# First aggregation and hidden-layer pass re-pipelined per slot across the vector, scalar and tensor engines, with an earlier start and a shorter statistics tail

A Trainium2 kernel in raw Bass, reviewed for correctness before it was run.

## The reference

~~~python
import numpy as np
import jax
import jax.numpy as jnp
def _softmax(x, axis=-1):
    return jax.nn.softmax(x, axis=axis)
def _gelu(x):
    return jax.nn.gelu(x, approximate=True)
def _silu(x):
    return jax.nn.silu(x)
def _sigmoid(x):
    return jax.nn.sigmoid(x)
def _layernorm(x, axis=-1, eps=1e-05):
    m = jnp.mean(x, axis=axis, keepdims=True)
    v = jnp.var(x, axis=axis, keepdims=True)
    return (x - m) / jnp.sqrt(v + eps)
def _scatter_add(tgt, idx, src, axis=0):
    return tgt.at[idx].add(src)
def _segment_sum(src, seg, n):
    return jax.ops.segment_sum(src, seg, n)
kernel_name = 'mk_adj_resnorm_d4_adj_r2_0cf339'
def setup_inputs(seed: int=0):
    np.random.seed(seed)
    _w = jnp.asarray
    def _rec_inputs():
        import jax
        import jax.numpy as jnp
        _gk = jax.random.key(seed)
        x = -0.0003929 + 0.9999 * jax.random.normal(jax.random.fold_in(_gk, 1), (32, 256, 128), jnp.float32)
        _a = jax.random.bernoulli(jax.random.fold_in(_gk, 2), 0.0078125, (256, 256))
        _a = jnp.logical_or(_a, jnp.swapaxes(_a, -1, -2))
        _a = jnp.logical_or(_a, jnp.eye(256, dtype=bool))
        _af = _a.astype(jnp.float32)
        _af = _af * jax.random.uniform(jax.random.fold_in(_gk, 3), (256, 256), jnp.float32, 0.05, 1)
        adj = _af
        return (x, adj)
    x, adj = _rec_inputs()
    def _L0_gnn_setup():
        import jax, jax.numpy as jnp
        import numpy as np
        EPS = 1e-05
        def _batchnorm(x, gamma, beta):
            mu = jnp.mean(x, axis=0)
            var = jnp.var(x, axis=0)
            return (x - mu) * jax.lax.rsqrt(var + EPS) * gamma + beta
        key = jax.random.key(seed)
        ks = jax.random.split(key, 4)
        b, n, d, h, o = (32, 1024, 128, 256, 128)
        features = jax.random.normal(ks[0], (b, n, d), dtype=jnp.float32)
        A = jax.random.uniform(ks[1], (n, n), dtype=jnp.float32)
        lim1 = float(np.sqrt(6.0 / (d + h)))
        W1 = jax.random.uniform(ks[2], (h, d), minval=-lim1, maxval=lim1, dtype=jnp.float32)
        b1 = jnp.zeros((h,), jnp.float32)
        lim2 = float(np.sqrt(6.0 / (h + o)))
        W2 = jax.random.uniform(ks[3], (o, h), minval=-lim2, maxval=lim2, dtype=jnp.float32)
        b2 = jnp.zeros((o,), jnp.float32)
        g1 = jnp.ones((h,), jnp.float32)
        be1 = jnp.zeros((h,), jnp.float32)
        g2 = jnp.ones((o,), jnp.float32)
        be2 = jnp.zeros((o,), jnp.float32)
        return {'features': features, 'A': A, 'W1': W1, 'b1': b1, 'g1': g1, 'be1': be1, 'W2': W2, 'b2': b2, 'g2': g2, 'be2': be2}
    _L0_gnn_all = _L0_gnn_setup()
    _L0_gnn_in = {k: v for k, v in _L0_gnn_all.items() if k in ('W1', 'b1', 'g1', 'be1', 'W2', 'b2', 'g2', 'be2')}
    del _L0_gnn_all
    def _L1_gnn_setup():
        import jax, jax.numpy as jnp
        import numpy as np
        BT, N, D, HEADS, E = (512, 64, 128, 4, 256)
        LRELU_SLOPE = 0.2
        EPS = 1e-08
        key = jax.random.key(seed)
        ks = jax.random.split(key, 8)
        d = D
        return {'H': jax.random.normal(ks[0], (BT, N, d), jnp.float32), 'W_lin': jax.random.normal(ks[1], (d, d), jnp.float32) / np.sqrt(d).astype(np.float32), 'W_val': jax.random.normal(ks[2], (d, d), jnp.float32) / np.sqrt(d).astype(np.float32), 'a': jax.random.normal(ks[3], (HEADS, d // HEADS), jnp.float32), 'W_out': jax.random.normal(ks[4], (d, d), jnp.float32) / np.sqrt(d).astype(np.float32), 'A0': jax.random.uniform(ks[5], (N, N), jnp.float32), 'src': jax.random.randint(ks[6], (E,), 0, N, jnp.int32), 'dst': jax.random.randint(ks[7], (E,), 0, N, jnp.int32)}
    _L1_gnn_all = _L1_gnn_setup()
    _L1_gnn_in = {k: v for k, v in _L1_gnn_all.items() if k in ('W_lin', 'W_val', 'a', 'W_out', 'src', 'dst')}
    del _L1_gnn_all
    def _L2_gnn_setup():
        import jax, jax.numpy as jnp
        import numpy as np
        N = 2048
        NFEAT, NHID, NCLASS = (128, 256, 128)
        B = 4
        def _slconv(x, adj, S, W):
            support = jnp.einsum('bnf,fh->bnh', x, W)
            weighting = adj * S
            return jnp.einsum('nm,bmh->bnh', weighting, support)
        key = jax.random.key(seed)
        ks = jax.random.split(key, 6)
        x = jax.random.normal(ks[0], (B, N, NFEAT), dtype=jnp.float32)
        adj = jax.random.uniform(ks[1], (N, N), dtype=jnp.float32)
        S = jnp.ones((N, N), dtype=jnp.float32)
        W1 = jax.random.normal(ks[2], (NFEAT, NHID), dtype=jnp.float32) / np.sqrt(NFEAT)
        W2 = jax.random.normal(ks[3], (NHID, 2 * NHID), dtype=jnp.float32) / np.sqrt(NHID)
        W3 = jax.random.normal(ks[4], (2 * NHID, NCLASS), dtype=jnp.float32) / np.sqrt(2 * NHID)
        return {'x': x, 'adj': adj, 'S': S, 'W1': W1, 'W2': W2, 'W3': W3}
    _L2_gnn_all = _L2_gnn_setup()
    _L2_gnn_in = {k: v for k, v in _L2_gnn_all.items() if k in ('W1', 'W2', 'W3')}
    del _L2_gnn_all
    def _L3_gnn_setup():
        import jax, jax.numpy as jnp
        import numpy as np
        ALPHA = 0.2
        key = jax.random.key(seed)
        k1, k2, k3, k4 = jax.random.split(key, 4)
        B, N, Fin, Fout = (8, 1024, 128, 128)
        h = jax.random.normal(k1, (B, N, Fin), dtype=jnp.float32)
        adj = jax.random.randint(k2, (N, N), 0, 2).astype(jnp.float32)
        adj = jnp.maximum(adj, jnp.eye(N, dtype=jnp.float32))
        def xavier(k, shape, gain=1.414):
            fan_in, fan_out = (shape[0], shape[1])
            a = gain * np.sqrt(6.0 / (fan_in + fan_out))
            return jax.random.uniform(k, shape, dtype=jnp.float32, minval=-a, maxval=a)
        W = xavier(k3, (Fin, Fout))
        a = xavier(k4, (2 * Fout, 1))
        return {'h': h, 'adj_matrix': adj, 'W': W, 'a': a}
    _L3_gnn_all = _L3_gnn_setup()
    _L3_gnn_in = {k: v for k, v in _L3_gnn_all.items() if k in ('W', 'a')}
    del _L3_gnn_all
    return {'x': x, 'adj': adj, 'L0_gnn_W1': _L0_gnn_in['W1'], 'L0_gnn_b1': _L0_gnn_in['b1'], 'L0_gnn_g1': _L0_gnn_in['g1'], 'L0_gnn_be1': _L0_gnn_in['be1'], 'L0_gnn_W2': _L0_gnn_in['W2'], 'L0_gnn_b2': _L0_gnn_in['b2'], 'L0_gnn_g2': _L0_gnn_in['g2'], 'L0_gnn_be2': _L0_gnn_in['be2'], 'L1_gnn_W_lin': _L1_gnn_in['W_lin'], 'L1_gnn_W_val': _L1_gnn_in['W_val'], 'L1_gnn_a': _L1_gnn_in['a'], 'L1_gnn_W_out': _L1_gnn_in['W_out'], 'L1_gnn_src': _L1_gnn_in['src'], 'L1_gnn_dst': _L1_gnn_in['dst'], 'L2_gnn_W1': _L2_gnn_in['W1'], 'L2_gnn_W2': _L2_gnn_in['W2'], 'L2_gnn_W3': _L2_gnn_in['W3'], 'L3_gnn_W': _L3_gnn_in['W'], 'L3_gnn_a': _L3_gnn_in['a']}
def reference(x, adj, L0_gnn_W1, L0_gnn_b1, L0_gnn_g1, L0_gnn_be1, L0_gnn_W2, L0_gnn_b2, L0_gnn_g2, L0_gnn_be2, L1_gnn_W_lin, L1_gnn_W_val, L1_gnn_a, L1_gnn_W_out, L1_gnn_src, L1_gnn_dst, L2_gnn_W1, L2_gnn_W2, L2_gnn_W3, L3_gnn_W, L3_gnn_a):
    import jax
    import jax.numpy as jnp
    def _L0_gnn_ref(features, A, W1, b1, g1, be1, W2, b2, g2, be2):
        import jax, jax.numpy as jnp
        import numpy as np
        EPS = 1e-05
        def _batchnorm(x, gamma, beta):
            mu = jnp.mean(x, axis=0)
            var = jnp.var(x, axis=0)
            return (x - mu) * jax.lax.rsqrt(var + EPS) * gamma + beta
        b, n, d = features.shape
        A_norm = A + jnp.eye(n, dtype=A.dtype)
        deg = jnp.sum(A_norm, axis=0) + jnp.sum(A_norm, axis=1) - jnp.diagonal(A_norm)
        dinv = jax.lax.rsqrt(deg)
        A_hat = A_norm * dinv[:, None] * dinv[None, :]
        agg = jnp.einsum('nm,bmd->bnd', A_hat, features)
        x = agg.reshape(-1, d)
        h = jax.nn.relu(_batchnorm(x @ W1.T + b1, g1, be1))
        out = h @ W2.T + b2
        out = _batchnorm(out, g2, be2)
        return out.reshape(b, n, -1)
    def _L1_gnn_ref(H, W_lin, W_val, a, W_out, A0, src, dst):
        import jax, jax.numpy as jnp
        import numpy as np
        BT, N, D, HEADS, E = (512, 64, 128, 4, 256)
        LRELU_SLOPE = 0.2
        EPS = 1e-08
        bt, n, d = H.shape
        h, dh = a.shape
        Xq = (H @ W_lin.T).reshape(bt, n, h, dh)
        Xv = (H @ W_val.T).reshape(bt, n, h, dh)
        Qs = Xq[:, src]
        Kt = Xq[:, dst]
        e = jnp.einsum('behd,hd->beh', jax.nn.leaky_relu(Qs + Kt, LRELU_SLOPE), a)
        e = e + jnp.log(A0[src, dst] + EPS)[None, :, None]
        e_t = e.transpose(1, 0, 2)
        m = jax.ops.segment_max(e_t, src, num_segments=n)
        ex = jnp.exp(e_t - m[src])
        denom = jax.ops.segment_sum(ex, src, num_segments=n)
        attn = ex / denom[src]
        Vt = Xv[:, dst].transpose(1, 0, 2, 3)
        Y = jax.ops.segment_sum(attn[..., None] * Vt, src, num_segments=n)
        Y = Y.transpose(1, 0, 2, 3).reshape(bt, n, d)
        return Y @ W_out.T
    def _L2_gnn_ref(x, adj, S, W1, W2, W3):
        import jax, jax.numpy as jnp
        import numpy as np
        N = 2048
        NFEAT, NHID, NCLASS = (128, 256, 128)
        B = 4
        def _slconv(x, adj, S, W):
            support = jnp.einsum('bnf,fh->bnh', x, W)
            weighting = adj * S
            return jnp.einsum('nm,bmh->bnh', weighting, support)
        h = jax.nn.relu(_slconv(x, adj, S, W1))
        h = jax.nn.relu(_slconv(h, adj, S, W2))
        return _slconv(h, adj, S, W3)
    def _L3_gnn_ref(h, adj_matrix, W, a):
        import jax, jax.numpy as jnp
        import numpy as np
        ALPHA = 0.2
        Fout = W.shape[1]
        Wh = jnp.einsum('bnf,fo->bno', h, W)
        a1, a2 = (a[:Fout, 0], a[Fout:, 0])
        s1 = Wh @ a1
        s2 = Wh @ a2
        e = s1[:, :, None] + s2[:, None, :]
        e = jnp.where(e >= 0, e, ALPHA * e)
        e = jnp.where(adj_matrix[None] == 0, -jnp.inf, e)
        attention = jax.nn.softmax(e, axis=-1)
        h_prime = jnp.einsum('bij,bjo->bio', attention, Wh)
        return h_prime
    x = _layernorm(x + _L0_gnn_ref(x, adj, L0_gnn_W1, L0_gnn_b1, L0_gnn_g1, L0_gnn_be1, L0_gnn_W2, L0_gnn_b2, L0_gnn_g2, L0_gnn_be2), axis=-1)
    x = _layernorm(x + _L1_gnn_ref(x, L1_gnn_W_lin, L1_gnn_W_val, L1_gnn_a, L1_gnn_W_out, adj, L1_gnn_src, L1_gnn_dst), axis=-1)
    x = _layernorm(x + _L2_gnn_ref(x, adj, adj, L2_gnn_W1, L2_gnn_W2, L2_gnn_W3), axis=-1)
    x = _layernorm(x + _L3_gnn_ref(x, adj, L3_gnn_W, L3_gnn_a), axis=-1)
    return x
_drawn_inputs = setup_inputs
def setup_inputs(seed=0):
    import zlib
    import numpy as np
    out = dict(_drawn_inputs(seed))
    spreads = {'L0_gnn_b1': (0.0, 0.1),
     'L0_gnn_g1': (1.0, 0.2),
     'L0_gnn_be1': (0.0, 0.1),
     'L0_gnn_b2': (0.0, 0.1),
     'L0_gnn_g2': (1.0, 0.2),
     'L0_gnn_be2': (0.0, 0.1)}
    factors = {}
    for name, (base, spread) in spreads.items():
        noise = np.random.default_rng([zlib.crc32(name.encode()), seed]).standard_normal(out[name].shape)
        drawn = base * np.exp(spread * noise) if base else spread * noise
        out[name] = jnp.asarray(drawn.astype(out[name].dtype))
    for name, factor in factors.items():
        out[name] = (out[name] * factor).astype(out[name].dtype)
    return out
~~~

## The kernel before

This version passed the check below.

Parts that the change does not touch are left out, as marked.

~~~python
from contextlib import ExitStack
import concourse.bass as bass
from concourse import mybir
F32 = mybir.dt.float32
F32R = mybir.dt.float32r
I32 = mybir.dt.int32
ALU = mybir.AluOpType
ACT = mybir.ActivationFunctionType
AX_X = mybir.AxisListType.X
P = 128
B, N, D = 32, 256, 128
T = N // P
E = 256
ET = E // P
HEADS = 4
DH = D // HEADS
H0 = 256
H2A, H2B = 256, 512
GA, GB = H2A // P, H2B // P
Q = B // 2
IT = Q // 2
W = 2 * N
BN_EPS = 1e-5
LN_EPS = 1e-5
LOG_EPS = 1e-8
SLOPE = 0.2
BIG = 1e30
def build(nc, x, adj, adj_t, w1_t, w2_t, bn_cols, wv_t, wq_t, a_head, wo_t, src,
          dst, edge_cols, l2w1, l2w2, l2w3, l3w, l3a, l3w_t, out):
    ctx = ExitStack()
    with ctx:
        def sb(name, shape, dt=F32, scope=ctx):
            return scope.enter_context(nc.sbuf_tensor(name, shape, dt))
        def sem(name):
            return ctx.enter_context(nc.semaphore(name))
        def hilo(name, shape, scope=ctx):
            return sb(name + "_hi", shape, F32R, scope), sb(name + "_lo", shape, F32R, scope)
        psum = ctx.enter_context(nc.psum_tensor("psum", [P, 8, 512], F32))
# ... lines 39 to 134 left out
        def ln_stats(dve, y, p, ln):
            wait_apart(dve, dc, ln.added, 2 * p + 2)
            for s in range(2):
                for k in range(4):
                    i = dve.bn_stats(ln.st[:, s, k, :], y(s, k // 2, k % 2))
            i.then_inc(ln.stats, 2)
            wait_apart(dve, dc, ln.stats, 2 * p + 2)
            for s in range(2):
                for k in range(4):
# ... lines 144 to 171 left out
        def ln_scale(act, y, p, s, ln):
# ... lines 173 to 176 left out
            i.then_inc(ln.done, 1)
        def three(pe, o, lhs, rhs, start, stop):
            pe.matmul(o, lhs[0], rhs[0], start=start, stop=False)
            pe.matmul(o, lhs[0], rhs[1], start=False, stop=False)
# ... lines 181 to 268 left out
        SMALL = 4
        HALF = P // 2
        SM_STEPS, SM_EXP, SM_RESULT = 10, 5, 9
        block = ctx.enter_context(nc.Block())
        @block.sync
        def _(sp):
            sp.dma_start(adj_sb, adj.rearrange("(t p) m -> p t m", p=P)).then_inc(s_adj, 16)
            sp.dma_start(adjt_sb, adj_t.rearrange("(t p) m -> p t m", p=P)).then_inc(s_adj, 16)
            def load_x(s, q, to):
                sp.dma_start(xin[:, s, 0, :, :], x_nat[:, 0, bass.ds(2 * q, 2), :]).then_inc(to[s], 16)
                sp.dma_start(xin[:, s, 1, :, :], x_nat[:, 1, bass.ds(2 * q, 2), :]).then_inc(to[s], 16)
            load_x(0, 0, x_in)
            load_x(1, 1, x_in)
# ... lines 282 to 288 left out
            with sp.Fori(1, IT) as p:
                for s in range(2):
                    sp.wait_ge(x0_lo, 2 * p + s - 1)
                    load_x(s, 2 * p + s, x_in)
            sp.wait_ge(x0_lo, Q)
            load_x(0, 0, x_in2)
            load_x(1, 1, x_in2)
# ... lines 296 to 320 left out
        def _(pool):
# ... lines 322 to 333 left out
            pool.iota(iota_row[:], pattern=[[1, N]], base=0, channel_multiplier=0,
                      allow_small_or_imprecise_dtypes=True).then_inc(pz, 1)
            pool.iota(iota_col[:], pattern=[[P, T]], base=0, channel_multiplier=1,
                      allow_small_or_imprecise_dtypes=True).then_inc(pz, 1)
            pool.memset(log_eps[:], LOG_EPS).then_inc(pz, 1)
            pool.memset(mhalf[:], -0.5).then_inc(pz, 1)
# ... lines 340 to 375 left out
            pool.tensor_scalar(mask[:], adj_sb, 0.0, -BIG, ALU.is_equal, ALU.mult)
            pool.tensor_tensor(wgt[1][:], sq[:], wgt[0][:], ALU.subtract).then_inc(wgt_ready, 1)
            pool.wait_ge(sorted_out, 1)
            for t in range(T):
# ... lines 380 to 394 left out
            def split_x1(p, s, first):
# ... lines 396 to 400 left out
                wait_apart(pool, pz, x1_hi, q + 1)
                pool.tensor_tensor(x1s[1][:, s], xn[:, q], x1s[0][:, s], ALU.subtract).then_inc(x1_lo, 1)
            ln_power(pool, 0, ln0)
            for s in range(2):
# ... lines 405 to 412 left out
            def weigh(s, q, first):
                if not first:
                    pool.wait_ge(wv_lo_ok, q - 1)
                v = vall[:, :, bass.ds(2 * q, 2), :].rearrange("p t j (h c) -> p t (j h) c", c=DH)
# ... lines 417 to 421 left out
            def split_x(p, s, first):
                q = 2 * p + s
                pool.wait_ge(ln1.done, q + 1)
                if not first:
                    pool.wait_ge(pt_done, q - 1)
                pool.tensor_copy(xs[0][:, s], xn[:, q]).then_inc(xs_hi, 1)
                wait_apart(pool, pz, xs_hi, q + 1)
                pool.tensor_tensor(xs[1][:, s], xn[:, q], xs[0][:, s], ALU.subtract).then_inc(xs_lo, 1)
            def split_x3(p, first):
                for s in range(2):
                    q = 2 * p + s
                    pool.wait_ge(ln2.done, q + 1)
                    if not first:
                        pool.wait_ge(ax_done, q - 1)
                    pool.tensor_copy(x3_hi[:, s], xn[:, q]).then_inc(x3_hi_ok, 1)
                    wait_apart(pool, pz, x3_hi_ok, q + 1)
                    pool.tensor_tensor(x3_lo[:, s], xn[:, q], x3_hi[:, s], ALU.subtract).then_inc(x3_lo_ok, 1)
            def step(p, two_ahead=True, ahead=True, behind=True, two_behind=True):
                if two_ahead:
                    for s in range(2):
# ... lines 442 to 446 left out
                if behind:
                    split_x3(p - 1, not two_behind)
                if ahead:
                    split_x(p + 1, 0, False)
# ... lines 451 to 455 left out
            for s in range(2):
                weigh(s, s, True)
            for s in range(2):
                weigh(s, 2 + s, False)
            ln_power(pool, 0, ln1)
            for s in range(2):
                split_x(0, s, True)
            step(0, behind=False, two_behind=False)
            step(1, two_behind=False)
            pool.wait_ge(ve_out, Q)
            pool.wait_ge(sm, 2 * SM_STEPS)
            with pool.Fori(2, IT - 2) as p:
                step(p)
            step(IT - 2, two_ahead=False)
            def end_power(s):
                pool.wait_ge(ln0.var, IT + s + 1)
                pool.tensor_tensor(ln0.r[:, s], ln0.v[:, s], mhalf[:, 0:4], ALU.pow).then_inc(ln0.rstd, 1)
            def fin_power(s, j):
                pool.wait_ge(ln1.var, IT + 2 * s + j + 1)
                pool.tensor_tensor(ln1.r[:, s, j::2], ln1.v[:, s, j::2], mhalf[:, 0:2], ALU.pow).then_inc(ln1.rstd, 1)
            ln_power(pool, IT - 2, ln2)
            ln_power(pool, IT - 3, ln3)
            end_power(0)
            end_power(1)
            ln_power(pool, IT - 2, ln3)
            for s in range(2):
                for j in range(2):
                    fin_power(s, j)
        @block.vector
        def _(dve):
            steps = [0]
            def link(ins):
                steps[0] += 1
                ins.then_inc(dc, 1)
                dve.wait_ge(dc, steps[0])
            dve.wait_ge(pz, 4)
            dve.wait_ge(s_adj, 32)
            for t in range(T):
                blk = slice(t * P, (t + 1) * P)
                dve.scalar_tensor_tensor(out=degm[:, t, :], in0=adj_sb[:, t, :], scalar=1.0, in1=adjt_sb[:, t, :],
                                         op0=ALU.mult, op1=ALU.add, accum_out=degc[:, 0, t:t + 1])
                i = dve.scalar_tensor_tensor(out=prod[:, t, blk], in0=adj_sb[:, t, blk], scalar=1.0, in1=ident[:],
                                             op0=ALU.mult, op1=ALU.mult, accum_out=degc[:, 1, t:t + 1])
            link(i)
            dve.tensor_tensor(degc[:, 2, :], degc[:, 0, :], degc[:, 1, :], ALU.subtract).then_inc(deg_ready, 1)
            dve.wait_ge(at_ready, 1)
            for t in range(T):
                blk = slice(t * P, (t + 1) * P)
                i = dve.tensor_tensor(at1[:, t, blk], at1[:, t, blk], ident[:], ALU.add)
            link(i)
            dve.wait_ge(deg_root, 1)
            dve.reciprocal(dinv[:], root[:]).then_inc(dinv_ready, 1)
            dve.wait_ge(dinv_spread, 1)
            for t in range(T):
                i = dve.scalar_tensor_tensor(out=at1[:, t, :], in0=at1[:, t, :], scalar=dinv[:, t:t + 1],
                                             in1=bank(0)[:, 0, 0:N], op0=ALU.mult, op1=ALU.mult)
            link(i)
            link(dve.tensor_copy(a_hat[0][:], at1[:]))
            dve.tensor_tensor(a_hat[1][:], at1[:], a_hat[0][:], ALU.subtract).then_inc(a_hat_ready, 1)
            def x0_low(p):
                for s in range(2):
                    dve.wait_ge(x0_hi, 2 * p + s + 1)
                    dve.tensor_tensor(x0[1][:, s], xin[:, s], x0[0][:, s], ALU.subtract).then_inc(x0_lo, 1)
            def agg_low(p):
                for s in range(2):
                    dve.wait_ge(agg_hi, 2 * p + s + 1)
                    dve.tensor_tensor(aggt[1][:, s, :], bank(s)[:, 0, :], aggt[0][:, s, :], ALU.subtract).then_inc(agg_lo, 1)
            def h_stats(p):
                for s in range(2):
                    q = 2 * p + s
                    wait_apart(dve, dc, h_out, q + 1)
                    for k in range(H0 // P):
                        i = dve.bn_stats(bst1[:, k, q, :], hraw[:, k, q, :])
                    i.then_inc(h_stat, 1)
            x0_low(0)
            dve.wait_ge(s_small, 16 * SMALL)
            link(dve.tensor_copy(w1t[0][:], w1_raw[:]))
            dve.tensor_tensor(w1t[1][:], w1_raw[:], w1t[0][:], ALU.subtract)
            agg_low(0)
            dve.wait_ge(keys_compared, 1)
            dve.tensor_reduce(rank[:], less[:], AX_X, ALU.add).then_inc(ranks_ready, 1)
            x0_low(1)
            with dve.Fori(1, IT - 1) as p:
                agg_low(p)
                x0_low(p + 1)
                h_stats(p - 1)
            agg_low(IT - 1)
            h_stats(IT - 2)
            h_stats(IT - 1)
            dve.wait_ge(h_stat, Q)
            cs = [0]
            def bn_link(ins):
                cs[0] += 1
                ins.then_inc(bn_chain, 1)
                dve.wait_ge(bn_chain, cs[0])
            def coefficients(ks, stats, bias, gamma, beta, turn):
                mean, rstd, scale, shift = (bco[:, c, ks] for c in range(4))
                for n, k in enumerate(range(ks.start, ks.stop)):
                    i = dve.bn_aggr(bagg[:, k, :], stats[n])
                i.then_inc(bn_var, 1)
                dve.wait_ge(bn_var, turn)
                if turn == 2:
                    dve.tensor_scalar(bagg[:, ks, 1], bagg[:, ks, 1], BN_EPS, None, ALU.add).then_inc(bn_eps, 1)
                bn_link(dve.tensor_tensor(mean, bagg[:, ks, 0], bias, ALU.add))
                if turn == 2:
                    dve.tensor_copy(oraw[:, Q - 1, :], bank(1)[:, 0, :]).then_inc(o_out, 1)
                bn_link(dve.tensor_tensor(shift, bias, mean, ALU.subtract))
                dve.wait_ge(bn_root, turn)
                if turn == 1:
                    bn_link(dve.reciprocal(rstd, rstd))
                bn_link(dve.tensor_tensor(scale, rstd, gamma, ALU.mult))
                bn_link(dve.tensor_tensor(shift, shift, scale, ALU.mult))
                return dve.tensor_tensor(shift, shift, beta, ALU.add)
            coefficients(slice(0, 2), [bst1[:, k].rearrange("p q c -> p (q c)") for k in range(2)],
                         bnp[:, 0:2], bnp[:, 2:4], bnp[:, 4:6], 1).then_inc(bn1_ready, 1)
            def o_stats(p, s):
                q = 2 * p + s
                dve.wait_ge(o_done, q + 1)
                dve.bn_stats(bst2[:, q, :], bank(s)[:, 0, :]).then_inc(o_stat, 1)
            def o_copy(p, s):
                q = 2 * p + s
                dve.tensor_copy(oraw[:, q, :], bank(s)[:, 0, :]).then_inc(o_out, 1)
            with dve.Fori(0, IT - 1) as p:
                for s in range(2):
                    o_stats(p, s)
                    o_copy(p, s)
            o_stats(IT - 1, 0)
            o_copy(IT - 1, 0)
# ... lines 584 to 587 left out
            def variance(p, ln, first):
                if not first:
                    wait_apart(dve, dc, ln.done, 2 * p)
                ln_stats(dve, row(p), p, ln)
                ln_var_eps(dve, p, ln)
# ... lines 593 to 595 left out
            def sum0(p):
                for s in range(2):
# ... lines 598 to 600 left out
                    dve.tensor_tensor(xn[:, q], bank(s)[:, 0, :].rearrange("p (t j d) -> p t j d", t=T, j=2),
                                      xin[:, s], ALU.add).then_inc(ln0.added, 1)
            def leaky(p):
                for s in range(2):
# ... lines 605 to 607 left out
            def variance0(p, first):
                if not first:
                    for s in range(2):
                        wait_apart(dve, dc, ln0_done[s], 2 * p)
                ln_stats(dve, row(p), p, ln0)
                ln_var_eps(dve, p, ln0)
            def apply0(p):
                dve.wait_ge(ln0.rstd, p + 1)
                for k in range(4):
                    y = row(p)(0, k // 2, k % 2)
                    i = dve.tensor_scalar(y, y, ln0.ag[:, 0, k, 0:1], ln0.r[:, 0, k:k + 1], ALU.subtract, ALU.mult)
                i.then_inc(ln0_done[0], 2)
            dve.wait_ge(o_done, Q)
# ... lines 621 to 644 left out
            def take_attention(half):
                dve.wait_ge(sm_t2, half + 1)
                sm_link(dve.tensor_copy(attn_t[:, :, half * HALF:(half + 1) * HALF],
                                        bank(6)[:, 0, 0:ET * HALF].rearrange("p (t c) -> p t c", t=ET)))
            def body(p, behind=True):
                variance0(p + 2, False)
                if behind:
# ... lines 652 to 673 left out
            def weighted_low(p, s):
                dve.wait_ge(wv_hi_ok, 2 * p + s + 1)
                dve.tensor_tensor(wv_lo[:, s], wv[:, s], wv_hi[:, s], ALU.subtract).then_inc(wv_lo_ok, 1)
            def both_low(p):
                for s in range(2):
# ... lines 679 to 686 left out
            def pt_low(p, s):
                dve.wait_ge(pt_hi, 2 * p + s + 1)
                dve.tensor_tensor(pt[1][:, s, :], bank(4 + s)[:, 0, :], pt[0][:, s, :], ALU.subtract).then_inc(pt_lo, 1)
            def h1_low(p, s):
                dve.wait_ge(h1_hi, 2 * p + s + 1)
                dve.scalar_tensor_tensor(out=h1[1][:, s].rearrange("p j t f -> p (j t f)"),
                                         in0=bank(2 * s, 2).rearrange("p k c -> p (k c)"), scalar=0.0,
                                         in1=h1[0][:, s].rearrange("p j t f -> p (j t f)"),
                                         op0=ALU.max, op1=ALU.subtract).then_inc(h1_lo, 1)
            def qt_low(p, s):
                dve.wait_ge(qt_hi, 2 * p + s + 1)
                dve.tensor_tensor(qt[1][:, s], bank(2 * s, 2), qt[0][:, s], ALU.subtract).then_inc(qt_lo, 1)
            def s3_low(p, s):
                dve.wait_ge(s3_hi, 2 * p + s + 1)
                dve.tensor_tensor(s3[1][:, s], bank(s)[:, 0, :].rearrange("p (t j d) -> p t j d", t=T, j=2),
                                  s3[0][:, s], ALU.subtract).then_inc(s3_lo, 1)
            def own_scores(p):
                for s in range(2):
                    q = 2 * p + s
                    wait_apart(dve, dc, ln2.done, q + 1)
                    for c in range(2):
                        for k in range(4):
# ... lines 709 to 711 left out
            def scores3(p):
                for s in range(2):
                    wait_apart(dve, dc, s2_done, 2 * p + s + 1)
                    for k in range(4):
                        i = dve.tensor_tensor_reduce(out=soft[:, s, k, :], in0=bank(4 + s)[:, 0, (k % 2) * N:(k % 2 + 1) * N],
# ... lines 717 to 732 left out
            def turned_low(p, slots=(0, 1)):
                for s in slots:
                    dve.wait_ge(ext_hi_ok, 2 * p + s + 1)
                    dve.tensor_tensor(ext_lo[:, s].rearrange("p j t n -> p (j t n)"),
                                      bank(2 * s, 2).rearrange("p k c -> p (k c)"),
                                      ext_hi[:, s].rearrange("p j t n -> p (j t n)"), ALU.subtract).then_inc(ext_lo_ok, 1)
            def weights3(p, first):
                if not first:
# ... lines 741 to 743 left out
            def sum3(p, first):
                dve.wait_ge(r_step, p + 1)
                for s in range(2):
# ... lines 747 to 756 left out
                    i.then_inc(ln3.added, 1)
            def step(p, two_ahead=True, ahead=True, behind=True, two_behind=True, between=None, beside=None):
                for s in range(2):
                    pt_low(p, s)
# ... lines 761 to 817 left out
            L, M, K = IT - 1, IT - 2, IT - 3
# ... lines 819 to 917 left out
            for k in range(4):
                y = xn[:, 2 * M, k // 2, k % 2, :]
                i = dve.tensor_scalar(y, y, ln2.ag[:, 0, k, 0:1], ln2.r[:, 0, k:k + 1], ALU.subtract, ALU.mult)
            i.then_inc(ln2.done, 1)
            qt_low(L, 1)
# ... lines 923 to 949 left out
            s3_low(L, 1)
            slot_scores(L, 0, 0, own_ok)
            end_maxima(0)
            add(L, 1, o2_done, 3, ln2)
            end_norm_stats(1)
            end_highest(0)
            end_leaky(0)
            end_norm(1)
            dve.wait_ge(exr_done, 2 * M + 4)
            slot_scores(L, 1, 1, s12_ok)
            slot_scores(L, 1, 0, own_ok)
            end_maxima(1)
            end_highest(1)
            end_leaky(1)
            dve.wait_ge(r_step, M + 1)
            for s in range(2):
                for j in range(2):
                    end_add(M, s, j, 6 - 2 * s, ri, ln3.added if j else None)
            ln_stats(dve, row(M), M, ln3)
            ln_var_eps(dve, M, ln3)
            def end_weights(s):
                dve.wait_ge(ex_ready, 2 * L + 2 * s + 2)
                dve.reciprocal(ri_last[:, s], rs[:, s]).then_inc(r_step, 1)
                dve.wait_ge(r_step, L + s + 1)
            end_weights(0)
            for j in range(2):
                end_add(L, 0, j, 2, ri_last, ln1.added)
                fin_norm_stats(0, j)
            end_weights(1)
            for j in range(2):
                fin_norm(0, j)
            ln_apply(dve, row(M), lambda t, j: row(M)(0, t, j), M, 0, ln3)
            for j in range(2):
                end_add(L, 1, j, 0, ri_last, ln1.added)
                fin_norm_stats(1, j)
            for j in range(2):
                fin_norm(1, j)
        @block.scalar
        def _(act):
            def x0_high(p):
                for s in range(2):
                    act.wait_ge(x_in[s], 32 * (p + 1))
                    act.activation(x0[0][:, s], xin[:, s], ACT.Copy).then_inc(x0_hi, 1)
            def agg_high(p):
                for s in range(2):
                    act.wait_ge(agg_done, 2 * p + s + 1)
                    act.activation(aggt[0][:, s, :], bank(s)[:, 0, :], ACT.Copy).then_inc(agg_hi, 1)
            def h_raw(p):
                for s in range(2):
                    q = 2 * p + s
                    act.wait_ge(h_done, q + 1)
                    act.activation(hraw[:, :, q, :], bank(2 + 2 * s, 2), ACT.Copy).then_inc(h_out, 1)
            act.wait_ge(s_adj, 32)
            act.activation(at1[:], adjt_sb, ACT.Copy).then_inc(at_ready, 1)
            act.wait_ge(deg_ready, 1)
            act.wait_ge(pz, 9)
            act.activation(root[:], degc[:, 2, :], ACT.Sqrt, bias=ones[:, 0:1]).then_inc(deg_root, 1)
            x0_high(0)
            with act.Fori(0, IT - 1) as p:
                agg_high(p)
                x0_high(p + 1)
                h_raw(p)
            agg_high(IT - 1)
            h_raw(IT - 1)
            act.wait_ge(edges_sorted, 1)
            act.activation(sorted_bc[:], bank(6)[:, 0, :].rearrange("p (a e) -> p a e", a=2), ACT.Copy)
            act.activation(wa[:].rearrange("p k d -> p (k d)"), bank(7)[:, 0, D:3 * D], ACT.Copy)
            act.activation(sorted_col[:], bank(7)[:, 0, 0:ET], ACT.Copy).then_inc(sorted_out, 1)
            def bn_sqrt(ks, turn):
                act.wait_ge(bn_var, turn)
                act.activation(bco[:, 1, ks], bagg[:, ks, 1], ACT.Sqrt, bias=eps[:]).then_inc(bn_root, 1)
            bn_sqrt(slice(0, 2), 1)
            act.wait_ge(bn1_ready, 1)
            with act.Fori(0, Q) as q:
                for k in range(H0 // P):
                    act.activation(hraw[:, k, q, :], hraw[:, k, q, :], ACT.Relu, bias=bco[:, 3, k:k + 1],
                                   scale=bco[:, 2, k:k + 1]).then_inc(relu_ready, 1)
            act.preload_act_table_set("natural_log_exp_and_others")
            act.wait_ge(adj_dst_done, 1)
            act.activation(adj_dst[:], bank(6)[:, 0, :].rearrange("p (t e) -> p t e", t=T), ACT.Copy).then_inc(adj_dst_out, 1)
            act.wait_ge(bn2_ready, 1)
            def bn_out(p, first):
                for s in range(2):
                    q = 2 * p + s
                    if not first:
                        act.wait_ge(t1_done, q - 1)
                    act.activation(bnt[:, s, :], oraw[:, q, :], ACT.Identity, bias=bco[:, 3, 2:3], scale=bco[:, 2, 2:3]).then_inc(bnt_ready, 1)
            def gathered(p):
                for s in range(2):
                    act.wait_ge(g_done, 2 * p + s + 1)
                    act.activation(g1[:, s].rearrange("p j k e -> p j (k e)"), gathered_bank(s), ACT.Copy).then_inc(g_out, 1)
            def projected(p, s):
                q = 2 * p + s
                act.wait_ge(z_done, q + 1)
                act.activation(z1[:, s, :], bank(2 + 2 * s)[:, 0, :], ACT.Copy).then_inc(z_ready, 1)
                act.wait_ge(ve_done, q + 1)
                act.activation(vall[:, :, bass.ds(2 * q, 2), :],
                               bank(3 + 2 * s)[:, 0, :].rearrange("p (t j d) -> p t j d", t=ET, j=2), ACT.Copy).then_inc(ve_out, 1)
            def scale0(p):
                act.wait_ge(ln0.rstd, p + 1)
                for k in range(4):
                    y = row(p)(1, k // 2, k % 2)
                    i = act.activation(y, y, ACT.Identity, bias=ln0.b[:, 1, k:k + 1], scale=ln0.r[:, 1, k:k + 1])
# ... lines 1053 to 1060 left out
            def weighted_high(p, s, first):
                act.wait_ge(wv_ready, 2 * p + s + 1)
                if not first:
                    act.wait_ge(y1_done, 2 * p + s - 1)
                act.activation(wv_hi[:, s], wv[:, s], ACT.Copy).then_inc(wv_hi_ok, 1)
            def y1_turned(p, s, psum_bank):
                act.wait_ge(y1_done, 2 * p + s + 1)
                act.activation(y1t[:, s, :], bank(psum_bank)[:, 0, :], ACT.Copy).then_inc(y1_out, 1)
            scale0(0)
            bn_out(3, False)
            scale0(1)
            with act.Fori(0, IT - 4) as p:
                gathered(p)
                bn_out(p + 4, False)
# ... lines 1075 to 1088 left out
            for s in range(2):
                weighted_high(0, s, True)
            y1_turned(0, 0, 6)
            y1_turned(0, 1, 0)
# ... lines 1093 to 1096 left out
            def pt_high(p, s):
                act.wait_ge(pt_done, 2 * p + s + 1)
                act.activation(pt[0][:, s, :], bank(4 + s)[:, 0, :], ACT.Copy).then_inc(pt_hi, 1)
            def h1_high(p, s):
                act.wait_ge(h1_done, 2 * p + s + 1)
                act.activation(h1[0][:, s].rearrange("p j t f -> p (j t f)"), bank(2 * s, 2).rearrange("p k c -> p (k c)"),
                               ACT.Relu).then_inc(h1_hi, 1)
            def qt_high(p, s):
                act.wait_ge(qt_done, 2 * p + s + 1)
                act.activation(qt[0][:, s], bank(2 * s, 2), ACT.Copy).then_inc(qt_hi, 1)
            def h2_relu(p, s, g):
                act.wait_ge(h2_done, GB * (2 * p + s) + g + 1)
                act.activation(h2[:, s, g, :], bank(4 + g)[:, 0, :], ACT.Relu).then_inc(h2_out, 1)
            def s3_high(p, s):
                act.wait_ge(s3_done, 2 * p + s + 1)
                act.activation(s3[0][:, s], bank(s)[:, 0, :].rearrange("p (t j d) -> p t j d", t=T, j=2),
                               ACT.Copy).then_inc(s3_hi, 1)
            def sum_scores(p):
                for s in range(2):
# ... lines 1116 to 1126 left out
            def turned_exps(p, s):
                act.wait_ge(exr_done, 2 * p + s + 1)
                act.activation(ext_hi[:, s].rearrange("p j t n -> p (j t n)"),
                               bank(2 * s, 2).rearrange("p k c -> p (k c)"), ACT.Copy).then_inc(ext_hi_ok, 1)
            def attended(p, s):
                act.wait_ge(ax_done, 2 * p + s + 1)
                act.activation(axt[:, s, :], bank(2 * s)[:, 0, :], ACT.Copy).then_inc(ax_out, 1)
            def step(p, two_ahead=True, ahead=True, behind=True, two_behind=True):
                for s in range(2):
                    pt_high(p, s)
# ... lines 1137 to 1178 left out
            L, M, K = IT - 1, IT - 2, IT - 3
# ... lines 1180 to 1198 left out
            def end_copied(u, j, base):
                act.wait_ge(exr_done, 2 * M + 2 * u + j + 1)
                if u >= 2:
                    act.wait_ge(ax_done, 2 * M + 2 * (u - 2) + j + 1)
                act.activation(h2[:, u % 2, j, :], bank(base + j)[:, 0, :], ACT.Copy).then_inc(ext_hi_ok, 1)
            def end_attended(u, j, base):
                act.wait_ge(ax_done, 2 * M + 2 * u + j + 1)
                act.activation(axt[:, u % 2, j * N:(j + 1) * N], bank(base + j)[:, 0, 0:N], ACT.Copy).then_inc(ax_out, 1)
            for s in range(2):
                pt_high(L, s)
# ... lines 1209 to 1231 left out
                slot_sums(M, s)
            s3_high(L, 0)
            attended(K, 1)
            relu1(0, 3)
            exps(M, 0)
            relu1(1, 4)
            exps(M, 1)
            s3_high(L, 1)
            for u, base in ((0, 6), (1, 4)):
                for j in range(2):
                    end_copied(u, j, base)
            end_sums(0)
            for j in range(2):
                end_attended(0, j, 6)
            end_exps(0)
            for j in range(2):
                end_attended(1, j, 4)
            for j in range(2):
                end_copied(2, j, 2)
            ln_scale(act, last_sum, K, 0, ln3)
            ln_scale(act, last_sum, K, 1, ln3)
            end_sums(1)
            for j in range(2):
                end_attended(2, j, 2)
            end_exps(1)
            for j in range(2):
                end_copied(3, j, 0)
            for j in range(2):
                end_attended(3, j, 0)
            act.wait_ge(ln3.done, 2 * M + 1)
            ln_scale(act, row(M), M, 1, ln3)
        @block.tensor
        def _(pe):
            pe.wait_ge(pz, 9)
            pe.wait_ge(dinv_ready, 1)
            for t in range(T):
                i = pe.transpose(bank(0)[:, 0, t * P:(t + 1) * P], dinv[:, t:t + 1].broadcast_to([P, P]), ident[:])
            i.then_inc(dinv_spread, 1)
            pe.wait_ge(a_hat_ready, 1)
            def pass1(p, first):
                for s in range(2):
                    pe.wait_ge(x0_lo, 2 * p + s + 1)
                    for j in range(2):
                        for t in range(T):
                            i = three(pe, bank(s)[:, 0, j * N:(j + 1) * N], [h[:, s, t, j, :] for h in x0],
                                      [h[:, t, :] for h in a_hat], t == 0, t == T - 1)
                    i.then_inc(agg_done, 1)
                for s in range(2):
                    q = 2 * p + s
                    pe.wait_ge(agg_lo, q + 1)
                    if not first:
                        pe.wait_ge(h_out, q - 1)
                    for k in range(H0 // P):
                        i = three(pe, bank(2 + 2 * s + k)[:, 0, :], [h[:, k * P:(k + 1) * P] for h in w1t],
                                  [h[:, s, :] for h in aggt], True, True)
                    i.then_inc(h_done, 1)
            pass1(0, True)
            with pe.Fori(1, IT) as p:
                pass1(p, False)
            pe.wait_ge(edges_ranked, 1)
            for k in range(2):
                for t in range(ET):
                    pe.matmul(bank(6)[:, 0, k * E:(k + 1) * E], ecol_bc[:, k, t, :], perm[:, t, :], start=(t == 0), stop=(t == ET - 1))
            pe.wait_ge(s_wts, 16 * 12)
            pe.wait_ge(s_small, 16 * SMALL)
            for k in range(2):
                pe.matmul(bank(7)[:, 0, (k + 1) * D:(k + 2) * D], l3a_s[:, k:k + 1].broadcast_to([P, P]), l3wt_s[:], start=True, stop=True)
            for m in range(ET):
                for t in range(ET):
                    i = pe.matmul(bank(7)[:, 0, m:m + 1], perm[:, t, m * P:(m + 1) * P], ecol_f[:, 0, t:t + 1],
                                  start=(t == 0), stop=(t == ET - 1))
            i.then_inc(edges_sorted, 1)
            def pass2(p, first):
                for s in range(2):
                    q = 2 * p + s
                    if not first:
                        pe.wait_ge(o_out, q - 1)
                    for k in range(H0 // P):
                        pe.wait_ge(relu_ready, 2 * q + k + 1)
                        i = pe.matmul(bank(s)[:, 0, :], w2t[:, k, :], hraw[:, k, q, :], start=(k == 0), stop=(k == 1))
                    i.then_inc(o_done, 1)
            pass2(0, True)
            with pe.Fori(1, IT) as p:
                pass2(p, False)
            pe.wait_ge(sel_ready, 1)
            for n in range(T):
                for t in range(T):
                    i = pe.matmul(bank(6)[:, 0, n * E:(n + 1) * E], adjt_sb[:, t, n * P:(n + 1) * P], sdst[:, t, :],
                                  start=(t == 0), stop=(t == T - 1))
            i.then_inc(adj_dst_done, 1)
            pe.wait_ge(weights_split, 1)
            pe.wait_ge(o_out, Q)
            def turn_out(p, first):
                for s in range(2):
                    q = 2 * p + s
                    pe.wait_ge(bnt_ready, q + 1)
                    if not first:
                        pe.wait_ge(ln0.added, q - 1)
                    for t in range(T):
# ... lines 1331 to 1334 left out
            def gather(p, first):
                for s in range(2):
                    q = 2 * p + s
                    pe.wait_ge(x1_lo, q + 1)
                    if not first:
                        pe.wait_ge(z_ready, q - 1)
                        pe.wait_ge(ve_out, q - 1)
# ... lines 1342 to 1346 left out
            def project(p):
                for s in range(2):
                    pe.wait_ge(g_out, 2 * p + s + 1)
                    pe.matmul(bank(2 + 2 * s)[:, 0, :], wvq[:, 1, :], g1[:, s, :, 0, :], start=True, stop=True).then_inc(z_done, 1)
                    for e in range(ET):
                        for j in range(2):
                            k = 2 * e + j
                            i = pe.matmul(bank(3 + 2 * s)[:, 0, k * D:(k + 1) * D], g1[:, s, j, 1, e * P:(e + 1) * P],
                                          wvq[:, 0, :], start=True, stop=True)
                    i.then_inc(ve_done, 1)
            def score(p):
                for s in range(2):
                    q = 2 * p + s
                    pe.wait_ge(l_ready, q + 1)
                    for e in range(ET):
                        for j in range(2):
                            i = pe.matmul(bank(7)[:, 0, bass.ds(e * P + HEADS * (2 * q + j), HEADS)],
                                          l1[:, s, j * E + e * P:j * E + (e + 1) * P], head_a[:], start=True, stop=True)
                    i.then_inc(e_done, 1)
            turn_out(0, True)
            turn_out(1, False)
            pe.wait_ge(picked, 1)
# ... lines 1369 to 1371 left out
            turn_out(2, False)
            gather(0, True)
            turn_out(3, False)
            project(0)
# ... lines 1376 to 1484 left out
            def output3(p, s):
# ... lines 1486 to 1491 left out
                i.then_inc(o3_done, 1)
            def step(p, first=False, ahead=True, behind=True, two_behind=True, beside=None):
                for s in range(2):
                    if two_behind:
# ... lines 1496 to 1562 left out
            L, M, K = IT - 1, IT - 2, IT - 3
# ... lines 1564 to 1655 left out
def kernel(**inputs):
# ... lines 1657 to 1674 left out
    aps = {k: nc.dram_tensor("in_" + k, v.shape, mybir.dt.from_np(v.dtype), kind="ExternalInput").ap() for k, v in arrays.items()}
    out = nc.dram_tensor("out_x", (B, N, D), F32, kind="ExternalOutput").ap()
# ... lines 1677 to 1680 left out
~~~

## The change

The change splits the first pass into per-slot steps, so that each engine alternates between one slot's hidden-layer work and the next aggregation instead of handling both slots in blocks. The tensor engine issues `hidden0` for an old step and then `aggregate` for a new one, and the scalar engine follows the same order. The high half of the first split of x, `x0_high(0, 0)`, and the square-root table load move ahead of the scalar engine's `deg_ready` wait. For the last two steps, the batch-norm statistics are taken straight from PSUM so that they need not wait for the copy into `hraw`.

~~~diff
--- before.py
+++ after.py
@@ -504,45 +504,51 @@
                 i = dve.tensor_tensor(at1[:, t, blk], at1[:, t, blk], ident[:], ALU.add)
             link(i)
             dve.wait_ge(deg_root, 1)
             dve.reciprocal(dinv[:], root[:]).then_inc(dinv_ready, 1)
+            def x0_low(q, s):
+                dve.wait_ge(x0_hi, q + 1)
+                dve.tensor_tensor(x0[1][:, s], xin[:, s], x0[0][:, s], ALU.subtract).then_inc(x0_lo, 1)
+            def agg_low(q, s):
+                dve.wait_ge(agg_hi, q + 1)
+                dve.tensor_tensor(aggt[1][:, s, :], bank(s)[:, 0, :], aggt[0][:, s, :], ALU.subtract).then_inc(agg_lo, 1)
+            def h_stats(q):
+                wait_apart(dve, dc, h_out, q + 1)
+                for k in range(H0 // P):
+                    i = dve.bn_stats(bst1[:, k, q, :], hraw[:, k, q, :])
+                i.then_inc(h_stat, 1)
+            def last_stats(q, s):
+                dve.wait_ge(h_done, q + 1)
+                for k in range(H0 // P):
+                    i = dve.bn_stats(bst1[:, k, q, :], bank(2 + 2 * s + k)[:, 0, :])
+                i.then_inc(h_stat, 1)
+            x0_low(0, 0)
             dve.wait_ge(dinv_spread, 1)
             for t in range(T):
                 i = dve.scalar_tensor_tensor(out=at1[:, t, :], in0=at1[:, t, :], scalar=dinv[:, t:t + 1],
                                              in1=bank(0)[:, 0, 0:N], op0=ALU.mult, op1=ALU.mult)
             link(i)
             link(dve.tensor_copy(a_hat[0][:], at1[:]))
             dve.tensor_tensor(a_hat[1][:], at1[:], a_hat[0][:], ALU.subtract).then_inc(a_hat_ready, 1)
-            def x0_low(p):
-                for s in range(2):
-                    dve.wait_ge(x0_hi, 2 * p + s + 1)
-                    dve.tensor_tensor(x0[1][:, s], xin[:, s], x0[0][:, s], ALU.subtract).then_inc(x0_lo, 1)
-            def agg_low(p):
-                for s in range(2):
-                    dve.wait_ge(agg_hi, 2 * p + s + 1)
-                    dve.tensor_tensor(aggt[1][:, s, :], bank(s)[:, 0, :], aggt[0][:, s, :], ALU.subtract).then_inc(agg_lo, 1)
-            def h_stats(p):
-                for s in range(2):
-                    q = 2 * p + s
-                    wait_apart(dve, dc, h_out, q + 1)
-                    for k in range(H0 // P):
-                        i = dve.bn_stats(bst1[:, k, q, :], hraw[:, k, q, :])
-                    i.then_inc(h_stat, 1)
-            x0_low(0)
+            x0_low(1, 1)
             dve.wait_ge(s_small, 16 * SMALL)
             link(dve.tensor_copy(w1t[0][:], w1_raw[:]))
             dve.tensor_tensor(w1t[1][:], w1_raw[:], w1t[0][:], ALU.subtract)
-            agg_low(0)
+            for s in range(2):
+                agg_low(s, s)
+                x0_low(2 + s, s)
             dve.wait_ge(keys_compared, 1)
             dve.tensor_reduce(rank[:], less[:], AX_X, ALU.add).then_inc(ranks_ready, 1)
-            x0_low(1)
             with dve.Fori(1, IT - 1) as p:
-                agg_low(p)
-                x0_low(p + 1)
-                h_stats(p - 1)
-            agg_low(IT - 1)
-            h_stats(IT - 2)
-            h_stats(IT - 1)
+                for s in range(2):
+                    agg_low(2 * p + s, s)
+                    x0_low(2 * p + 2 + s, s)
+                    h_stats(2 * p - 2 + s)
+            for s in range(2):
+                agg_low(Q - 2 + s, s)
+                h_stats(Q - 4 + s)
+            for s in range(2):
+                last_stats(Q - 2 + s, s)
             dve.wait_ge(h_stat, Q)
             cs = [0]
             def bn_link(ins):
                 cs[0] += 1
@@ -985,33 +991,38 @@
             for j in range(2):
                 fin_norm(1, j)
         @block.scalar
         def _(act):
-            def x0_high(p):
-                for s in range(2):
-                    act.wait_ge(x_in[s], 32 * (p + 1))
-                    act.activation(x0[0][:, s], xin[:, s], ACT.Copy).then_inc(x0_hi, 1)
-            def agg_high(p):
-                for s in range(2):
-                    act.wait_ge(agg_done, 2 * p + s + 1)
-                    act.activation(aggt[0][:, s, :], bank(s)[:, 0, :], ACT.Copy).then_inc(agg_hi, 1)
-            def h_raw(p):
-                for s in range(2):
-                    q = 2 * p + s
-                    act.wait_ge(h_done, q + 1)
-                    act.activation(hraw[:, :, q, :], bank(2 + 2 * s, 2), ACT.Copy).then_inc(h_out, 1)
+            def x0_high(p, s):
+                act.wait_ge(x_in[s], 32 * (p + 1))
+                act.activation(x0[0][:, s], xin[:, s], ACT.Copy).then_inc(x0_hi, 1)
+            def agg_high(q, s):
+                act.wait_ge(agg_done, q + 1)
+                act.activation(aggt[0][:, s, :], bank(s)[:, 0, :], ACT.Copy).then_inc(agg_hi, 1)
+            def h_raw(q, s):
+                act.wait_ge(h_done, q + 1)
+                act.activation(hraw[:, :, q, :], bank(2 + 2 * s, 2), ACT.Copy).then_inc(h_out, 1)
+            act.preload_act_table_set("sqrt_and_others")
             act.wait_ge(s_adj, 32)
             act.activation(at1[:], adjt_sb, ACT.Copy).then_inc(at_ready, 1)
+            x0_high(0, 0)
             act.wait_ge(deg_ready, 1)
             act.wait_ge(pz, 9)
             act.activation(root[:], degc[:, 2, :], ACT.Sqrt, bias=ones[:, 0:1]).then_inc(deg_root, 1)
-            x0_high(0)
-            with act.Fori(0, IT - 1) as p:
-                agg_high(p)
-                x0_high(p + 1)
-                h_raw(p)
-            agg_high(IT - 1)
-            h_raw(IT - 1)
+            x0_high(0, 1)
+            for s in range(2):
+                agg_high(s, s)
+                x0_high(1, s)
+            with act.Fori(1, IT - 1) as p:
+                for s in range(2):
+                    h_raw(2 * p - 2 + s, s)
+                    agg_high(2 * p + s, s)
+                    x0_high(p + 1, s)
+            for s in range(2):
+                h_raw(Q - 4 + s, s)
+                agg_high(Q - 2 + s, s)
+            for s in range(2):
+                h_raw(Q - 2 + s, s)
             act.wait_ge(edges_sorted, 1)
             act.activation(sorted_bc[:], bank(6)[:, 0, :].rearrange("p (a e) -> p a e", a=2), ACT.Copy)
             act.activation(wa[:].rearrange("p k d -> p (k d)"), bank(7)[:, 0, D:3 * D], ACT.Copy)
             act.activation(sorted_col[:], bank(7)[:, 0, 0:ET], ACT.Copy).then_inc(sorted_out, 1)
@@ -1267,28 +1278,34 @@
             for t in range(T):
                 i = pe.transpose(bank(0)[:, 0, t * P:(t + 1) * P], dinv[:, t:t + 1].broadcast_to([P, P]), ident[:])
             i.then_inc(dinv_spread, 1)
             pe.wait_ge(a_hat_ready, 1)
-            def pass1(p, first):
-                for s in range(2):
-                    pe.wait_ge(x0_lo, 2 * p + s + 1)
-                    for j in range(2):
-                        for t in range(T):
-                            i = three(pe, bank(s)[:, 0, j * N:(j + 1) * N], [h[:, s, t, j, :] for h in x0],
-                                      [h[:, t, :] for h in a_hat], t == 0, t == T - 1)
-                    i.then_inc(agg_done, 1)
-                for s in range(2):
-                    q = 2 * p + s
-                    pe.wait_ge(agg_lo, q + 1)
-                    if not first:
-                        pe.wait_ge(h_out, q - 1)
-                    for k in range(H0 // P):
-                        i = three(pe, bank(2 + 2 * s + k)[:, 0, :], [h[:, k * P:(k + 1) * P] for h in w1t],
-                                  [h[:, s, :] for h in aggt], True, True)
-                    i.then_inc(h_done, 1)
-            pass1(0, True)
-            with pe.Fori(1, IT) as p:
-                pass1(p, False)
+            def aggregate(q, s):
+                pe.wait_ge(x0_lo, q + 1)
+                for j in range(2):
+                    for t in range(T):
+                        i = three(pe, bank(s)[:, 0, j * N:(j + 1) * N], [h[:, s, t, j, :] for h in x0],
+                                  [h[:, t, :] for h in a_hat], t == 0, t == T - 1)
+                i.then_inc(agg_done, 1)
+            def hidden0(q, s, first):
+                pe.wait_ge(agg_lo, q + 1)
+                if not first:
+                    pe.wait_ge(h_out, q - 1)
+                for k in range(H0 // P):
+                    i = three(pe, bank(2 + 2 * s + k)[:, 0, :], [h[:, k * P:(k + 1) * P] for h in w1t],
+                              [h[:, s, :] for h in aggt], True, True)
+                i.then_inc(h_done, 1)
+            for s in range(2):
+                aggregate(s, s)
+            for s in range(2):
+                hidden0(s, s, True)
+                aggregate(2 + s, s)
+            with pe.Fori(2, IT) as p:
+                for s in range(2):
+                    hidden0(2 * p - 2 + s, s, False)
+                    aggregate(2 * p + s, s)
+            for s in range(2):
+                hidden0(Q - 2 + s, s, False)
             pe.wait_ge(edges_ranked, 1)
             for k in range(2):
                 for t in range(ET):
                     pe.matmul(bank(6)[:, 0, k * E:(k + 1) * E], ecol_bc[:, k, t, :], perm[:, t, :], start=(t == 0), stop=(t == ET - 1))
~~~

## The check

The check is the build for the chip, then a run in the instruction-level simulator with its race detector on. The run must end, and the outputs must be finite and agree with the reference within bounds. The ways it can end:

A. it passes
B. a data race: two accesses to the same memory (SBUF, PSUM or DRAM) that nothing orders, a PSUM bank conflict among them
C. a semaphore race: a wait that different increments can meet, or an increment or clear that is not ordered with a wait and can change what the wait sees
D. deadlock or hang: instructions wait on each other for ever, whether the build finds the cycle, the simulator stops, or the run times out
E. NaN or inf turns up in an output or on the way
F. wrong values: finite, but they differ from the reference by more than the check allows
G. a read of memory that was never written or still holds another tile's data, or an access out of bounds
H. the build refuses the kernel: no space, an operand or instruction that the hardware rules do not allow, or a check of the builder such as low-precision accumulation
I. the chip stops the program with an error

## The review, before the run

Numbers used: Q = 16, IT = 8.

**Counts.**
- Tensor: `aggregate` runs for q = 0,1, then 2,3, then 4..15. `hidden0` runs for 0,1, then 2..13, then 14,15.
- Scalar: `x0_high` covers 0..15. `agg_high` covers 0,1, then 2..13, then 14,15. `h_raw` covers 0..11, then 12,13, then 14,15.
- Vector: `x0_low` covers 0..15 and `agg_low` covers 0..15. `h_stats` covers 0..13 and `last_stats` covers 14,15, so `dve.wait_ge(h_stat, Q)` is met.
- Every semaphore rises in q order.

**Deadlock.** For trip p, `hidden0(2p-2+s)` needs `agg_lo` and `h_out` from the previous trip. `agg_high(2p+s)` follows `h_raw(2p-2+s)` on the scalar engine, and the tensor engine issues the matching pair in the same order. `x0_high(p+1, s)` needs a load that waits only for `x0_lo >= 2p+1+s`, met one trip earlier. The early `x0_low(0, 0)` needs `x0_high(0, 0)`, which comes before the scalar engine's `deg_ready` wait. No cycle found.

**x0 and xin.** `x0_high` for q follows `agg_high(q-2)`, whose `agg_done` wait proves that the matmuls have finished reading. The low half follows `agg_low(q-2)`. Reloads of `xin` wait on `x0_lo`, which follows both reads. Safe.

**aggt.** `agg_high(q)` follows `h_raw(q-2)` and its `h_done` wait, so the old halves have been consumed. `agg_low(q)` follows through `agg_hi`. Safe.

**Banks 0 and 1.** `aggregate(q)` follows `hidden0(q-2)`, which waits for `agg_lo >= q-1`. That increment comes after both the scalar and the vector read of the bank. The degree broadcast in bank 0 is consumed before `a_hat_ready`. Safe.

**w1t.** Both halves are written before `agg_low(0)` in vector order, and `hidden0(0)` waits for `agg_lo`. Safe.

**hraw for q = 14, 15.** No engine now waits for `h_out` of 15 or 16, and the scalar engine's Relu loop reads these rows in place. The order still closes. `bn_sqrt` follows both copies on the scalar engine and increments `bn_root`. The vector engine waits for it before `bn1_ready`, and the Relu loop waits for that.

**Banks 2 to 5, last two steps.** This place deserves the least trust.
- The scalar side runs `act.wait_ge(h_done, q + 1)` and then copies `bank(2 + 2 * s, 2)`.
- The new vector side runs `dve.wait_ge(h_done, q + 1)` and then `dve.bn_stats(..., bank(2 + 2 * s + k)[:, 0, :])`.
- For q = 14 both wait for 15 and read banks 2 and 3. For q = 15 both wait for 16 and read banks 4 and 5.
- No semaphore runs from one reader to the other. `last_stats` never waits for `h_out`, and `h_raw` never waits for `h_stat`. The latest preceding link is `h_stats(13)` waiting for `h_out >= 14`, which does not cover these copies.
- In the old form `h_stats` waited for `h_out` and read SBUF. Elsewhere in the visible first pass, as in `agg_high` then `agg_low`, a bank shared by these two engines is read strictly one after the other.
- The Trainium skill's page "PSUM — Partial Sum Buffer" says a ScalarE read and a VectorE read of one bank and quadrant at the same time collide. It reports wrong data and an error status for that pair.
- The values are not at risk under a plain memory model, since both accesses are reads. The outcome depends on whether the race detector counts read against read as a bank conflict.

Later writes to these banks come after `bn1_ready`, so no write is involved.

**Build, shapes, numerics.** `bn_stats` on a PSUM bank of 512 columns is already used by `o_stats`. The statistics see the same fp32 results. `sqrt_and_others` is a shipped set, and Copy is available in every set. Earlier x0 writes could matter only if x0 shares storage with setup scratch in omitted lines, and nothing shown suggests that.

Chances: A 0.38, B 0.53, C 0.02, D 0.02, E 0.01, F 0.01, G 0.01, H 0.01, I 0.01.

Forecast: B

## The result

The version failed with a data race.

~~~text
PsumBankConflict: PSUM bank conflict (core 0): Activation READ(psum) and the earlier DVE READ(psum) both use PSUM bank 2, partitions 0-31, and nothing orders them: the earlier instruction is DVE instruction #76 and engine Activation is only synchronized with DVE instructions through #70. Two engines may not access one 2048-byte PSUM bank within the same 32-partition quadrant at the same time, reads included and whether or not their bytes overlap (here partitions 0-127 on DVE and 0-127 on Activation): the bank is one single-ported RAM per partition and the hardware does not arbitrate. On trn2 the NEFF runs to completion and NRT reports TRAINIUM_NC_ERROR_TYPE_PSUM_COLLISION (NRT_EXEC_COMPLETED_WITH_ERR, code 1004), a colliding read can return corrupted data and a colliding Activation or DVE write is mostly dropped; measured for every pairing of a PE write, an Activation read or write and a DVE read or write in one block, clean across quadrants and across banks. Order the two with a semaphore wait, or put them on different banks. (neuron-cc's scheduler fences such pairs, in a pass concourse does not run; Tile serializes the accesses to each PSUM bank.)
Prior Instruction I-796 : DVE BNStats wait:S[h_done]>=15 out=[dt.float32@bst1_set+84:[[192, 128], [1, 6]]] in=[dt.float32@psum_set+1024:[[4096, 128], [1, 512]]] 
Current Instruction I-2553 : ACT Activation wait:S[h_done]>=15 out=[dt.float32@hraw_set+7168:[[16384, 128], [8192, 2], [1, 512]]] in=[dt.float32@psum_set+1024:[[4096, 128], [1, 1024]], 0, 1, 0] func=ActivationFunctionType.Copy  update:S[h_out]++1
~~~

## The repair

A later version passed the same check. Against the failing version:

~~~diff
--- before.py
+++ after.py
@@ -1015,18 +1015,19 @@
             with act.Fori(1, IT - 1) as p:
                 for s in range(2):
                     h_raw(2 * p - 2 + s, s)
                     agg_high(2 * p + s, s)
                     x0_high(p + 1, s)
             for s in range(2):
                 h_raw(Q - 4 + s, s)
                 agg_high(Q - 2 + s, s)
             for s in range(2):
+                act.wait_ge(h_stat, Q - 1 + s)
                 h_raw(Q - 2 + s, s)
             act.wait_ge(edges_sorted, 1)
             act.activation(sorted_bc[:], bank(6)[:, 0, :].rearrange("p (a e) -> p a e", a=2), ACT.Copy)
             act.activation(wa[:].rearrange("p k d -> p (k d)"), bank(7)[:, 0, D:3 * D], ACT.Copy)
             act.activation(sorted_col[:], bank(7)[:, 0, 0:ET], ACT.Copy).then_inc(sorted_out, 1)
             def bn_sqrt(ks, turn):
                 act.wait_ge(bn_var, turn)
                 act.activation(bco[:, 1, ks], bagg[:, ks, 1], ACT.Sqrt, bias=eps[:]).then_inc(bn_root, 1)
             bn_sqrt(slice(0, 2), 1)
~~~

## Why

**The fault.** The change gives banks 2 to 5 a second reader for the last two steps. On the vector engine, `last_stats` runs `dve.wait_ge(h_done, q + 1)` and then `dve.bn_stats(bst1[:, k, q, :], bank(2 + 2 * s + k)[:, 0, :])`. On the scalar engine, `h_raw` runs `act.wait_ge(h_done, q + 1)` and then copies `bank(2 + 2 * s, 2)` into `hraw`. One increment of `h_done` releases both, and neither waits for the other.

In the version before, `h_stats` waited for `h_out` and read `hraw` in SBUF. That wait kept the vector engine behind the copy, and in this pass only the scalar engine read these banks.

**The trip.** The tool's operands name it. `hraw_set+7168` is 14 × 512, and `bst1_set+84` is 14 × 6, so q = 14, s = 0, k = 0. `psum_set+1024` is 2 × 512, which is bank 2. Both instructions carry `wait:S[h_done]>=15`.

**The instruction numbers.** They can be counted from the vector block, one per compute instruction.
- There are 21 up to and including the `tensor_reduce` into `rank`.
- The loop `dve.Fori(1, IT - 1)` makes 6 trips of 8 instructions, so it ends at #69.
- `agg_low(14)` is #70, `h_stats(12)` is #71 and #72, `agg_low(15)` is #73, and `h_stats(13)` is #74 and #75.
- The first `bn_stats` of `last_stats(14)` is #76.

This explains "only synchronized with DVE instructions through #70". The scalar engine's knowledge of the vector engine comes through the tensor engine. `hidden0(14)` waits for `agg_lo` at 15, which is `agg_low(14)`, and then raises `h_done` to 15. Nothing later on the vector engine reaches the scalar engine before the copy. In the other direction the last direct waits are `agg_low(15)` for `agg_hi` at 16 and `h_stats(13)` for `h_out` at 14, and on the scalar engine both increments come before the copy for q = 14.

**The repair.** It adds one line, `act.wait_ge(h_stat, Q - 1 + s)`, before the last two `h_raw` calls.
- For s = 0 it waits for 15. `h_stats` raises `h_stat` once for each of q = 0 to 13, which makes 14, so 15 is the increment of `last_stats(14)`.
- For s = 1 it waits for 16, the increment of `last_stats(15)`.
- The increment sits on the second `bn_stats` of the pair, after the first in vector order, so both banks have been read before the copy starts.

This is a real order between the two readers, so it cures the conflict and does not merely silence the check. It adds no cycle: `last_stats` needs `h_done` and the earlier `h_out` values, and none of these depends on the delayed copies. The statistics still do not wait for the copies, but `bn_sqrt` follows the copies on the scalar engine and these now wait for the statistics; no timing is shown, so how much of the shorter tail is kept is open.

The reordering of `aggregate` and `hidden0`, the early `x0_low(0, 0)`, the table preload and the per-slot x0 helpers have nothing to do with the fault. They stand unchanged in the version that passed.

**Not settled.** The report covers bank 2 at q = 14 only. Bank 3, and banks 4 and 5 at q = 15, have the same missing order by the code, but no run shows them reported. Restoring `wait_apart(dve, dc, h_out, q + 1)` before the PSUM statistics should also order the pair, but would make the statistics wait for the copies again (not run).

## On a chip

Yes, harm is likely: the Trainium skill's page "PSUM — Partial Sum Buffer" reports that overlapping ScalarE and VectorE reads of one bank and quadrant end in status 1004, and that colliding readers mostly get wrong data. Here one `h_done` increment releases two reads of the same banks on all 128 partitions, so they may well overlap, and both `hraw` and the batch-norm statistics could be damaged. How often the two would overlap in this kernel was not run.

## The review in hindsight

The review was right, in letter and in place. The deciding step was to look for a link between the two new readers instead of stopping at their shared producer: "`last_stats` never waits for `h_out`, and `h_raw` never waits for `h_stat`." It also placed the steps and banks correctly: q = 14 on banks 2 and 3, q = 15 on banks 4 and 5.

There is one real flaw. It left 0.38 on a pass because "The outcome depends on whether the race detector counts read against read as a bank conflict." The page it cited already treats two reads as a collision, and the check covers PSUM bank conflicts.

It also worked out only the link from the scalar to the vector engine. The path the tool judged ran the other way, from `agg_low(14)` through `hidden0(14)` and `h_done`. That path could have been traced from the diff in a few lines.

## What to carry to other kernels

When a change makes a second engine read a PSUM bank directly, where it used to read an SBUF copy, the wait on the copy disappears and the two readers may be left unordered. A shared wait on the producer orders each reader after the write, but not the readers against each other, and unordered reads of one bank and quadrant by two engines count as a conflict. List all engines that touch the bank in that step and find a semaphore from one to the next. Letting one reader wait on the other's increment, as the repair here did, orders the two and lets the other go first; check what then queues behind the delayed reader, since the time was not measured here.
